# A change to a kernel

A Trainium2 kernel in raw Bass. Each change is traced through the code before it is run; then its result is given, and at the end why.

## The inputs

The reference program's inputs, by name, type and shape:

~~~text
x: float32 [32, 56, 256]
ctx_512: float32 [32, 1500, 64]
L0_attn_ln_w: float32 [256]
L0_attn_ln_b: float32 [256]
L0_attn_in_proj_W: float32 [96, 256]
L0_attn_conv_w: float32 [96, 1, 3]
L0_attn_conv_b: float32 [96]
L0_attn_x_proj_W: float32 [38, 96]
L0_attn_dt_proj_W: float32 [96, 6]
L0_attn_dt_proj_b: float32 [96]
L0_attn_A_log: float32 [96, 16]
L0_attn_D_param: float32 [96]
L0_attn_out_proj_W: float32 [256, 96]
L0_xattn_Wq: float32 [2048, 256]
L0_xattn_w_kc_q: float32 [16, 128, 192]
L0_xattn_w_kc_kv: float32 [16, 128, 64]
L0_xattn_W_qr: float32 [16, 192, 64]
L0_xattn_W_kr: float32 [16, 64, 64]
L0_xattn_Wo: float32 [256, 2048]
L0_ffn_gate_w: float32 [704, 256]
L0_ffn_up_w: float32 [704, 256]
L0_ffn_down_w: float32 [256, 704]
L0_ffn_gate_s: float32 [704]
L0_ffn_up_s: float32 [704]
L0_ffn_down_s: float32 [256]
L1_attn_Wq1: float32 [256, 256]
L1_attn_Wq2: float32 [256, 256]
L1_attn_Wk: float32 [256, 256]
L1_attn_Wv: float32 [256, 256]
L1_attn_Wlam: float32 [256, 16]
L1_attn_Wo: float32 [256, 256]
L1_xattn_Wq: float32 [256, 256]
L1_xattn_Wkv_expand: float32 [512, 64]
L1_xattn_Wout: float32 [256, 256]
L1_ffn_router_w: float32 [256, 32]
L1_ffn_router_bias: float32 [32]
L1_ffn_w_gate: float32 [32, 256, 128]
L1_ffn_w_up: float32 [32, 256, 128]
L1_ffn_w_down: float32 [32, 128, 256]
L1_ffn_sw_gate: float32 [256, 256]
L1_ffn_sw_up: float32 [256, 256]
L1_ffn_sw_down: float32 [256, 256]
~~~

## The kernel

This version passes the check below. Parts that the changes do not touch are left out, as marked.

~~~python
import numpy as np
import concourse.bass as bass
from concourse import mybir
from concourse.alu_op_type import AluOpType as ALU
F32 = mybir.dt.float32
F32R = mybir.dt.float32r
BF16 = mybir.dt.bfloat16
ACT = mybir.ActivationFunctionType
AX = mybir.AxisListType
NSEQ, S, D = 32, 56, 256
T = NSEQ * S
TILE = 2 * S
NT = T // TILE
CHUNK = 8 * S
NCH = T // CHUNK
TPC = CHUNK // TILE
KD = D // 128
EPS = 1e-5
DI, NS, DTR, KW = 96, 16, 6, 3
H = 16
# ... lines 21 to 28 left out
NE, NEX, NG, TOPG, TOPK, IE = 32, 34, 8, 4, 8, 128
# ... lines 30 to 34 left out
        self.sem, self.credit = nc.alloc_semaphore(name), credit
    def at(self, count):
        return count + self.credit
class Chain:
    def __init__(self, nc, name):
        self.sem, self.base, self.n = nc.alloc_semaphore(name), 0, 0
# ... lines 41 to 51 left out
def build(nc, a, out, stages=6):
    cursor = [((nc.sbuf_base + 63) // 64) * 64]
    def sb(name, shape, dt=F32):
        size = int(np.prod(shape[1:])) * (2 if dt == BF16 else 4)
        size = (size + 63) // 64 * 64
        h = nc.alloc_sbuf_tensor_at(name, shape, dt, offset=cursor[0])
        cursor[0] += size
        return h
    def sig(name, credit=0):
        s = Signal(nc, name, credit)
        if credit:
            rings.append(s)
        return s
    rings = []
    ps = nc.alloc_psum_tensor("ps", [128, 8, 512], F32)
    x_tok = sb("x_tok", [TILE, NT, D])
    feat_base = cursor[0]
    x_feat = sb("x_feat", [128, KD, T])
# ... lines 70 to 81 left out
    phase_base = cursor[0]
# ... lines 83 to 112 left out
    cursor[0] = phase_base
    q_all = sb("q_all", [128, H, T], F32R)
# ... lines 115 to 121 left out
    cursor[0] = xn_base
    a_rope = sb("a_rope", [HALFQ, 4, S])
    cursor[0] = m_end
# ... lines 125 to 131 left out
    cursor[0] = feat_base
    a_xlo = sb("a_xlo", [128, KD, T], F32R)
    cursor[0] = after_q
# ... lines 135 to 143 left out
    cursor[0] = feat_base
# ... lines 145 to 148 left out
    cursor[0] = after_q
# ... lines 150 to 159 left out
    f_y = sb("f_y", [TILE, 2, D])
    cursor[0] = phase_base
    n_w = sb("n_w", [128, 4, KD, D])
    n_lam = sb("n_lam", [128, KD, H])
    n_wo = sb("n_wo", [128, KD, D])
    z_wq = sb("z_wq", [128, KD, D])
    z_wkv = sb("z_wkv", [DC, 2 * D])
    z_wo = sb("z_wo", [128, KD, D])
    z_ctx = sb("z_ctx", [DC, T])
# ... lines 169 to 186 left out
    assert cursor[0] <= after_q - 4 * (H // 2) * D, "the last block's output weights lie beyond"
# ... lines 188 to 199 left out
    r_c2 = sb("r_c2", [TILE, NT, NG, NG])
    r_top = sb("r_top", [TILE, NT, 8])
    r_m = sb("r_m", [TILE, NT, NE])
    r_m2 = sb("r_m2", [TILE, NT, NE])
# ... lines 204 to 217 stand in the diff
    x_ld = sig("x_ld")
    tail_rdy = sig("tail_rdy", 2)
    tail_used = sig("tail_used", 2)
    ln_st = sig("ln_st")
# ... lines 222 to 224 left out
    xt_rdy = sig("xt_rdy")
# ... lines 226 to 253 left out
    n_sc, n_sub, n_exp, n_rr, n_p = sig("n_sc", 2), sig("n_sub"), sig("n_exp"), sig("n_rr", 2), sig("n_p")
    n_tr, n_te, n_pvm, n_ye, n_le = sig("n_tr"), sig("n_te", 1), sig("n_pvm", 2), sig("n_ye", 1), sig("n_le")
    r_mm = sig("r_mm", 2)
    r_cp, r_ex, r_sel, r_tr, r_te, r_st = (sig(n) for n in ("r_cp", "r_ex", "r_sel", "r_tr", "r_te", "r_st"))
# ... lines 258 to 264 stand in the diff
    import contextlib
    stack = contextlib.ExitStack()
    block = stack.enter_context(nc.Block())
    def turned(layer, t):
# ... lines 269 to 272 left out
    def _(sp):
        def store_result():
            for c in range(NCH):
                sp.wait_ge(xn_rdy.sem, xn_rdy.at(stages * NT + TPC * (c + 1)))
                sp.dma_start(out.rearrange("(t p) d -> p t d", p=TILE)[:, TPC * c:TPC * c + TPC, :],
                             x_tok[:, TPC * c:TPC * c + TPC, :]).then_inc(out_st.sem, 16)
# ... lines 279 to 292 left out
        with sp.Fori(0, NS // 2) as i:
            for j in range(2):
                n = 2 * i + j
                sp.wait_ge(m_dbu_rdy.sem, m_dbu_rdy.at(n - 1))
                sp.dma_start(m_bb[:, j, :], bc_dram[n].partition_broadcast(DI)).then_inc(m_bld[j].sem, 16)
                sp.wait_ge(m_hc.sem, m_hc.at(n - 1))
                sp.dma_start(m_cc[:, j, :], bc_dram[n + NS].partition_broadcast(DI)).then_inc(m_cld[j].sem, 16)
# ... lines 300 to 341 left out
        for dst, src in ((f_g[:], a["gate_T"].rearrange("(k p) n -> p k n", p=128)),
# ... lines 343 to 346 left out
                         (f_ds[:], a["down_s"].partition_broadcast(TILE))):
# ... lines 348 to 351 left out
        for k, name in enumerate(("N_Wq1", "N_Wq2", "N_Wk", "N_Wv")):
# ... lines 353 to 362 left out
            return
        sp.wait_ge(xt_rdy.sem, xt_rdy.at(4 * NT))
        for dst, src in ((r_w[:], a["router_w"].rearrange("(k p) n -> p k n", p=128)),
                         (r_b[:], a["router_bias"].partition_broadcast(TILE)),
# ... lines 367 to 386 stand in the diff
        ch = Chain(nc, "dve_chain")
        v = nc.vector
        def residual(k, t, bank, mul=1.0):
            dve.wait_ge(tail_rdy.sem, tail_rdy.at((k - 1) * NT + t + 1))
            v.scalar_tensor_tensor(x_tok[:, t, :], x_tok[:, t, :], mul, ps[0:TILE, bank, 0:D],
                                   ALU.mult, ALU.add).then_inc(tail_used.sem, 1)
            dve.wait_ge(tail_used.sem, tail_used.at((k - 1) * NT + t + 1))
            v.bn_stats(ln_stats[:, t, :], x_tok[:, t, :]).then_inc(ln_st.sem, 1)
        def norm(k):
# ... lines 396 to 398 left out
            v.tensor_tensor(ln_d[:], me, mo, ALU.subtract).then_inc(ch.sem, ch.one())
            v.tensor_tensor(ln_b[:], ve, vo, ALU.add).then_inc(ch.sem, ch.one())
            dve.wait_ge(ch.sem, ch.all())
            v.tensor_scalar(ln_mean[:], ln_a[:], 0.5, None, ALU.mult).then_inc(ch.sem, ch.one())
            v.tensor_tensor(ln_sq[:], ln_d[:], ln_d[:], ALU.mult).then_inc(ch.sem, ch.one())
            v.tensor_scalar(ln_b[:], ln_b[:], 1.0 / D, EPS, ALU.mult, ALU.add).then_inc(ch.sem, ch.one())
            dve.wait_ge(ch.sem, ch.all())
            v.scalar_tensor_tensor(ln_var[:], ln_sq[:], 0.25, ln_b[:], ALU.mult, ALU.add).then_inc(std_req.sem, 1)
# ... lines 407 to 409 left out
            for t in range(NT):
                if k == 0 and t >= 2:
                    dve.wait_ge(xt_mm.sem, xt_mm.at(t - 1))
                v.tensor_scalar(xn[:, t % 2, :] if k == 0 else x_tok[:, t, :], x_tok[:, t, :],
                                ln_mean[:, t:t + 1], ln_rstd[:, t:t + 1], ALU.subtract, ALU.mult
# ... lines 415 to 422 left out
        v.tensor_scalar(m_c[:], m_pad[:, :, 0:S], m_cw[:, 0:1], m_cb[:, 0:1], ALU.mult, ALU.add).then_inc(ch.sem, ch.one())
        dve.wait_ge(ch.sem, ch.all())
        v.scalar_tensor_tensor(m_c[:], m_pad[:, :, 1:1 + S], m_cw[:, 1:2], m_c[:], ALU.mult, ALU.add).then_inc(ch.sem, ch.one())
        dve.wait_ge(ch.sem, ch.all())
        v.scalar_tensor_tensor(m_c[:], m_pad[:, :, 2:2 + S], m_cw[:, 2:3], m_c[:], ALU.mult, ALU.add
# ... lines 428 to 433 left out
        v.tensor_scalar(m_a[:], m_a[:], -1.0, None, ALU.mult).then_inc(ch.sem, ch.one())
        dve.wait_ge(ch.sem, ch.all())
        v.tensor_tensor(m_u[:], flat_c, m_t2[:], ALU.mult).then_inc(m_silu.sem, 1)
        dve.wait_ge(m_silu.sem, m_silu.at(1))
        v.tensor_scalar(m_ud[:], m_u[:], m_dp[:, 0:1], None, ALU.mult).then_inc(m_silu.sem, 1)
# ... lines 439 to 444 left out
        v.tensor_tensor(m_t1[:], m_t1[:], m_t2[:], ALU.subtract).then_inc(m_abs.sem, 1)
# ... lines 446 to 450 left out
        v.tensor_tensor(m_t1[:], m_t1[:], m_sq[:], ALU.mult).then_inc(ch.sem, ch.one())
        dve.wait_ge(ch.sem, ch.all())
        v.tensor_tensor(m_sq[:], m_t1[:], m_t1[:], ALU.mult).then_inc(ch.sem, ch.one())
        dve.wait_ge(ch.sem, ch.all())
        v.tensor_scalar(m_ud2[:], m_sq[:], ATANH[-1], None, ALU.mult).then_inc(ch.sem, ch.one())
        for coef in ATANH[-2:0:-1]:
            dve.wait_ge(ch.sem, ch.all())
            v.scalar_tensor_tensor(m_ud2[:], m_ud2[:], coef, m_sq[:], ALU.add, ALU.mult).then_inc(ch.sem, ch.one())
        dve.wait_ge(ch.sem, ch.all())
        v.scalar_tensor_tensor(m_t1[:], m_ud2[:], ATANH[0], m_t1[:], ALU.add, ALU.mult).then_inc(ch.sem, ch.one())
# ... lines 461 to 464 left out
        v.tensor_scalar(flat_delta, m_t2[:], 0.001, None, ALU.mult).then_inc(m_dl.sem, 1)
        dve.wait_ge(m_dl.sem, m_dl.at(1))
        v.tensor_tensor(m_du[:], flat_delta, m_u[:], ALU.mult).then_inc(m_dl.sem, 1)
        with dve.Fori(0, NS // 2) as i:
            for j in range(2):
# ... lines 470 to 473 left out
                v.tensor_tensor_scan(m_h[:, j, :], m_da[:, j, :, :].rearrange("p a b -> p (a b)"), m_dbu[:, j, :],
                                     0.0, ALU.mult, ALU.add).then_inc(m_scan.sem, 1)
                dve.wait_ge(m_scan.sem, m_scan.at(n + 1))
                dve.wait_ge(m_cld[j].sem, m_cld[j].at(16 * (i + 1)))
                v.tensor_tensor(m_h[:, j, :], m_h[:, j, :], m_cc[:, j, :], ALU.mult).then_inc(m_hc.sem, 1)
        with dve.Fori(0, NT // 2) as i:
            for j in range(2):
                residual(1, 2 * i + j, TAIL[j], 2.0)
        norm(1)
        if stages < 2:
# ... lines 484 to 492 stand in the diff
            dve.wait_ge(a_prep_ev.sem, a_prep_ev.at(h + 1))
            v.tensor_tensor(a_wlo[:, j, :, :], ps[:, 6, 0:KD * DCQ].rearrange("p (k n) -> p k n", k=KD),
                            a_whi[:, j, :, :].bitcast(F32), ALU.subtract).then_inc(a_wl.sem, 1)
        for c in range(NCH):
            dve.wait_ge(a_xh.sem, a_xh.at(c + 1))
            cols = slice(CHUNK * c, CHUNK * c + CHUNK)
            v.tensor_tensor(a_xlo[:, :, cols], x_feat[:, :, cols], a_xhi[:, :, cols].bitcast(F32), ALU.subtract
# ... lines 500 to 506 stand in the diff
                    q = c % 2
                    dve.wait_ge(a_qb.sem, a_qb.at(u + 1))
                    dve.wait_ge(a_rt.sem, a_rt.at(u - 1))
                    for k, (half, tab) in enumerate(((0, 0), (1, 1), (1, 2), (0, 3))):
                        ins = v.tensor_tensor(
                            a_prod[:, q, k, :].rearrange("p (b s) -> p b s", s=S),
# ... lines 513 to 526 stand in the diff
                part = slice(4 * KP * r, 4 * KP * r + 4 * KP)
                v.tensor_tensor(b_klo[0:DC, j, part], ps[0:DC, r, 0:4 * KP], b_khi[0:DC, j, part].bitcast(F32),
                                ALU.subtract).then_inc(b_klev.sem, 1)
            for c in range(8):
# ... lines 531 to 538 left out
        def outputs(b, j):
# ... lines 540 to 545 left out
            for g in range(2):
                o = ps[0:TILE, g, 0:4 * (DC + 1)].rearrange("p (i d) -> p i d", i=4)
                v.tensor_tensor(b_ctx[:, j, 4 * g:4 * g + 4, :], o[:, :, 0:DC],
                                b_rs[:, j, 4 * g:4 * g + 4].unsqueeze(2).broadcast_to([TILE, 4, DC]), ALU.mult
# ... lines 550 to 568 left out
        with dve.Fori(0, NCH) as c:
            for b in range(FB):
                q, m = b % 2, (128 if b < 5 else 64)
                dve.wait_ge(f_sl.sem, f_sl.at(FB * c + b + 1))
                if b == 0:
                    dve.wait_ge(tail_rdy.sem, tail_rdy.at(2 * NT + 4 * c))
                v.scalar_tensor_tensor(f_h[0:m, b, :], ps[0:m, 2 + q, 0:CHUNK], f_us[0:m, b:b + 1],
                                       f_act[0:m, q, :], ALU.mult, ALU.mult).then_inc(f_hr.sem, 1)
            ch.enter(c, TPC)
            for s in range(TPC):
                t, j = TPC * c + s, s % 2
                dve.wait_ge(tail_rdy.sem, tail_rdy.at(2 * NT + t + 1))
                v.tensor_tensor(f_y[:, j, :], ps[0:TILE, TAIL[j], 0:D], f_ds[:], ALU.mult).then_inc(ch.sem, ch.one())
# ... lines 582 to 592 left out
        def softmax(base, t, j, ns):
# ... lines 594 to 610 left out
            else:
# ... lines 612 to 617 left out
                v.scalar_tensor_tensor(n_r[:, j, H:2 * H], n_r[:, j, H:2 * H], -1.0, n_l3[:, j, :],
                                       ALU.mult, ALU.mult).then_inc(n_rr.sem, 1)
# ... lines 620 to 664 left out
        step(v.tensor_tensor(c3(r_c2), c3(r_c2), r_lt[:].rearrange("p g e -> p (g e)").unsqueeze(1).broadcast_to(
            [TILE, NT, NG * NG]), ALU.mult))
# ... lines 667 to 669 left out
        step(v.tensor_tensor(r_m[:].rearrange("p t (g e) -> p (t g) e", e=4), quad,
                             f2(r_g3).unsqueeze(2).broadcast_to([TILE, NT * NG, 4]), ALU.mult))
# ... lines 672 to 678 left out
        step(v.tensor_tensor(r_m[:], r_m2[:], r_s[:], ALU.mult))
        step(v.tensor_reduce(r_den[:], r_m[:], AX.X, ALU.add))
        step(v.reciprocal(r_rden[:], r_den[:]))
        step(v.tensor_scalar(r_rden[:], r_rden[:], ROUTED_SCALE, None, ALU.mult))
        v.tensor_tensor(r_m2[:], r_m[:], r_rden[:].unsqueeze(2).broadcast_to([TILE, NT, NE]), ALU.mult
                        ).then_inc(r_sel.sem, 1)
        dve.wait_ge(xn_rdy.sem, xn_rdy.at(6 * NT))
        with dve.Fori(0, NCH) as c:
# ... lines 687 to 696 stand in the diff
    @block.scalar
    def _(act):
        copy = lambda dst, src, **kw: nc.scalar.activation(dst, src, ACT.Copy, **kw)
        ch = Chain(nc, "act_chain")
        def norm(k):
# ... lines 702 to 705 left out
            for p in range(NT // 2):
                act.wait_ge(xt_mm.sem, xt_mm.at(k * NT + 2 * p + 2))
                src = ps[:, XT[p % 2], 0:KD * 2 * TILE].rearrange("p (k n) -> p k n", k=KD)
                cols = slice(2 * TILE * p, 2 * TILE * p + 2 * TILE)
                if k == 0:
                    nc.scalar.activation(x_feat[:, 0, cols], src[:, 0, :], ACT.Identity,
                                         scale=m_lnw[:, 0:1], bias=m_lnb[:, 0:1])
                    nc.scalar.activation(x_feat[:, 1, cols], src[:, 1, :], ACT.Identity,
                                         scale=m_lnw[:, 1:2], bias=m_lnb[:, 1:2]).then_inc(xt_rdy.sem, 2)
                else:
                    copy(x_feat[:, :, cols], src).then_inc(xt_rdy.sem, 2)
# ... lines 717 to 719 left out
        for c in range(NCH):
            act.wait_ge(m_mm.sem, m_mm.at(c + 1))
            copy(m_pad[:, 8 * c:8 * c + 8, 1:1 + S],
# ... lines 723 to 728 left out
        for c in range(NCH):
            act.wait_ge(m_mm.sem, m_mm.at(NCH + c + 1))
            copy(m_dbc[:, CHUNK * c:CHUNK * c + CHUNK], ps[0:DTR + 2 * NS, c, 0:CHUNK]).then_inc(m_dbc_ev.sem, 1)
# ... lines 732 to 735 left out
        with act.Fori(0, NS // 2) as i:
            for j in range(2):
                n = 2 * i + j
                act.wait_ge(m_scan.sem, m_scan.at(n - 1))
                nc.scalar.activation(m_da[:, j, :, 1:S], m_delta[:, :, 1:S], ACT.Exp, scale=m_a[:, bass.ds(n, 1)]
                                     ).then_inc(m_da_rdy.sem, 1)
        act.wait_ge(m_ymm.sem, m_ymm.at(NS))
        with act.Fori(0, NCH) as c:
            for s in range(TPC):
                t, j = TPC * c + s, s % 2
                act.wait_ge(tail_rdy.sem, tail_rdy.at(t - 1))
                copy(m_y[:, j, :], ps[0:DI, c, TILE * s:TILE * s + TILE]).then_inc(m_yev.sem, 1)
# ... lines 748 to 750 left out
        def weights_out(pair, j):
            act.wait_ge(a_prep.sem, a_prep.at(2 * pair + j + 1))
            copy(a_whi[:, j, :, :], ps[:, 6, 0:KD * DCQ].rearrange("p (k n) -> p k n", k=KD))
            for e in range(2):
                copy(a_w2[:, j, :, e, :], ps[0:HALFQ, 7, 0:2 * DC].rearrange("p (k n) -> p k n", k=2))
            copy(w3[64 * j:64 * j + 64, pair, :], ps[64 * j:64 * j + 64, 7, 256:512]).then_inc(a_prep_ev.sem, 1)
        def queries_out(i, last):
# ... lines 758 to 768 stand in the diff
            if c == 0:
                weights_out(0, 0)
        with act.Fori(0, H // 2 - 1) as i:
            queries_out(i, False)
        queries_out(H // 2 - 1, True)
        def keys_out(nb, nj):
            if not (isinstance(nb, int) and nb == 0):
                act.wait_ge(b_st.sem, b_st.at(2 * KC * (nb - 1)))
            for r in range(3):
                act.wait_ge(b_rmm.sem, b_rmm.at(30 * nb + r + 1))
                for e in range(2):
                    ins = copy(b_khi[64 * e:64 * e + 64, nj, 4 * KP * r:4 * KP * r + 4 * KP],
                               ps[0:DC, r, 0:4 * KP])
                ins.then_inc(b_ktev.sem, 1)
        def rows_out(nb, nj):
            for r, n in enumerate((3, 3, 2)):
# ... lines 785 to 793 left out
        def sums_out(b):
            act.wait_ge(b_pv.sem, b_pv.at(KC * (b + 1)))
            if not (isinstance(b, int) and b == 0):
                act.wait_ge(b_otr.sem, b_otr.at(b))
            for g in range(2):
                copy(b_of[:, g, :], ps[0:DC + 1, 6 + g, 0:CHUNK]).then_inc(b_oev.sem, 1)
        def sequence(b, nb, nj):
            if not (isinstance(b, int) and b == 0):
# ... lines 802 to 809 left out
        copy(b_klo[64:128, :, :].rearrange("p a b -> p (a b)"),
             ident[64:128, MROW:MROW + 1].broadcast_to([64, 2 * KC * KP]))
        copy(b_q[64:128, :, :].rearrange("p a b -> p (a b)"), ident[64:128, 0:1].broadcast_to([64, 2 * NQ])
# ... lines 813 to 822 left out
        with act.Fori(0, NT // 2) as i:
            for j in range(2):
                t = 2 * i + j
                act.wait_ge(c_tr.sem, c_tr.at(t + 1))
                act.wait_ge(tail_rdy.sem, tail_rdy.at(NT + t - 1))
# ... lines 828 to 843 left out
        def queries_keys(base, t, j, ns):
# ... lines 845 to 852 left out
            copy(n_kf[:, j, :, :], ps[:, 1, 0:2 * TILE].rearrange("p (q n) -> p q n", n=TILE)).then_inc(n_ke.sem, 1)
# ... lines 854 to 857 left out
        def vals(base, t, j):
# ... lines 859 to 862 left out
            for e in range(2):
                ins = copy(vdst[:, :, :, e, HD * e:HD * e + HD], vsrc[:, :, :, e, :])
            ins.then_inc(n_ve.sem, 1)
        def turned_out(layer, t, g):
            act.wait_ge(n_tr.sem, n_tr.at(turned(layer, t) + g + 1))
            copy(n_pt[:, g, :], ps[0:S, 2 - 2 * (g % 2), 0:CHUNK]).then_inc(n_te.sem, 1)
# ... lines 869 to 872 left out
        def finish(layer, t, j, ns, ahead):
# ... lines 874 to 882 left out
            act.wait_ge(tail_rdy.sem, tail_rdy.at((3 + layer) * NT + t - 1))
            copy(n_yt[:, j, :, :], ps[:, 1, 256:256 + 2 * TILE].rearrange("p (k n) -> p k n", k=2)).then_inc(n_ye.sem, 1)
        act.wait_ge(n_zero.sem, n_zero.at(3))
        for layer, ns in ((0, 2), (1, 1)):
# ... lines 887 to 898 left out
                    finish(layer, t, j, ns, True)
                    vals(base, t + 2, j)
            finish(layer, NT - 2, 0, ns, True)
            finish(layer, NT - 1, 1, ns, False)
# ... lines 903 to 925 stand in the diff
        p = nc.gpsimd
        ch = Chain(nc, "pool_chain")
        p.memset(m_pad[:, :, 0:1], 0.0).then_inc(m_padz.sem, 1)
        p.memset(m_pad[:, :, S + 1:S + 2], 0.0).then_inc(m_padz.sem, 1)
        p.memset(m_da[:, :, :, 0:1], 0.0).then_inc(m_padz.sem, 1)
        pool.wait_ge(m_dl.sem, m_dl.at(2))
        with pool.Fori(0, NS // 2) as i:
            for j in range(2):
# ... lines 934 to 936 left out
                p.tensor_tensor(m_dbu[:, j, :], m_du[:], m_bb[:, j, :], ALU.mult).then_inc(m_dbu_rdy.sem, 1)
        if stages < 2:
            return
        with pool.Fori(0, H // 2) as i:
            for j in range(2):
                for c in range(NCH):
# ... lines 943 to 945 left out
                    p.tensor_tensor(a_rot[:, q, 0, :], a_prod[:, q, 0, :], a_prod[:, q, 1, :], ALU.subtract)
                    p.tensor_tensor(a_rot[:, q, 1, :], a_prod[:, q, 2, :], a_prod[:, q, 3, :], ALU.add
                                    ).then_inc(a_rt.sem, 1)
        def prepare(nb, nj):
# ... lines 950 to 952 left out
            p.tensor_tensor(b_tmp[:, :, 0:hd], kv[:, :, hd:DC], b_rope[:, 1, :, 0:hd], ALU.mult).then_inc(ch.sem, ch.one())
            p.tensor_tensor(b_tmp[:, :, hd:DC], kv[:, :, 0:hd], b_rope[:, 1, :, hd:DC], ALU.mult).then_inc(ch.sem, ch.one())
            pool.wait_ge(ch.sem, ch.all())
            p.tensor_tensor(kv, kv, b_rope[:, 0, :, :], ALU.mult).then_inc(ch.sem, ch.one())
            pool.wait_ge(ch.sem, ch.all())
            if not (isinstance(nb, int) and nb == 0):
                pool.wait_ge(b_pv.sem, b_pv.at(KC * (nb - 1)))
            p.tensor_tensor(b_kvr[:, nj, :, 0:DC], kv, b_tmp[:], ALU.add).then_inc(b_kvr_rdy.sem, 1)
            p.tensor_copy(b_q[0:DC, nj, :].rearrange("p (h s) -> p h s", s=S), q_all[0:DC, :, bass.ds(S * nb, S)]
# ... lines 962 to 981 left out
        def stationary(base, t, j, ns):
            pool.wait_ge(n_vp.sem, n_vp.at(base + t - 1))
            if ns == 2:
                p.tensor_copy(n_xf[:, j, :, :], x_feat[:, :, bass.ds(TILE * t, TILE)]).then_inc(n_xfr.sem, 1)
            else:
                p.tensor_copy(n_xf[0:DC, j, 0, :], z_ctx[:, bass.ds(TILE * t, TILE)]).then_inc(n_xfr.sem, 1)
            pool.wait_ge(n_ke.sem, n_ke.at(base + t + 1))
            pool.wait_ge(n_sc.sem, n_sc.at(base + t - 1))
            for half in range(2):
                for e in range(2):
                    ins = p.tensor_tensor(n_km[:, j, 2 * half + e, :, :],
                                          n_kf[:, j, half, S * e:S * e + S].unsqueeze(1).broadcast_to([128, 8, S]),
                                          n_hm[:].unsqueeze(2).broadcast_to([128, 8, S]), ALU.mult)
            ins.then_inc(n_kmr.sem, 1)
        def weigh(base, t, j, ns):
            pool.wait_ge(n_rr.sem, n_rr.at(base + t + 1))
            e4 = n_e[:, j, 0:2 * ns * CHUNK].rearrange("p (h k) -> p h k", k=S)
            p.tensor_tensor(e4, e4, n_r[:, j, 0:ns * H].unsqueeze(2).broadcast_to([TILE, ns * H, S]), ALU.mult
                            ).then_inc(n_p.sem, 1)
        for layer, ns in ((0, 2), (1, 1)):
# ... lines 1002 to 1004 left out
            if layer == 0:
                pool.wait_ge(xt_rdy.sem, xt_rdy.at(4 * NT))
# ... lines 1007 to 1018 left out
        pool.wait_ge(xt_rdy.sem, xt_rdy.at(6 * NT))
        p.memset(e_z[:], 0.0).then_inc(e_zr.sem, 1)
        with pool.Fori(0, NT // 2) as i:
            for j in range(2):
# ... lines 1023 to 1036 stand in the diff
        def take_waits():
            pe.sem_inc(pe_passed.sem, 1)
        def norm(k):
            if k == stages:
                return
            for t in range(NT):
                pe.wait_ge(xn_rdy.sem, xn_rdy.at(k * NT + t + 1))
                if t >= 4 or k:
                    pe.wait_ge(xt_rdy.sem, xt_rdy.at(k * NT + t - t % 2 - 2))
# ... lines 1046 to 1053 left out
        for c in range(NCH):
            pe.wait_ge(xt_rdy.sem, xt_rdy.at(TPC * (c + 1)))
            for k in range(KD):
                ins = mm(ps[0:DI, c, 0:CHUNK], m_in[:, k, :], x_feat[:, k, CHUNK * c:CHUNK * c + CHUNK],
# ... lines 1058 to 1061 left out
        for c in range(NCH):
            mm(ps[0:DTR + 2 * NS, c, 0:CHUNK], m_xp[:], m_u[:, CHUNK * c:CHUNK * c + CHUNK],
               start=True, stop=True).then_inc(m_mm.sem, 1)
        for c in range(NCH):
            pe.wait_ge(m_dbc_ev.sem, m_dbc_ev.at(c + 1))
            mm(ps[0:DI, 4 + c, 0:CHUNK], m_dt[:], m_dbc[0:DTR, CHUNK * c:CHUNK * c + CHUNK],
               start=True, stop=True).then_inc(m_mm.sem, 1)
        pe.wait_ge(m_silu.sem, m_silu.at(2))
        for c in range(NCH):
            mm(ps[0:DI, c, 0:CHUNK], ident[0:DI, 0:DI], m_ud[:, CHUNK * c:CHUNK * c + CHUNK],
               start=True, stop=False, skip_group_check=True)
        def add_state(n, j, last):
            pe.wait_ge(m_hc.sem, m_hc.at(n + 1))
            for c in range(NCH):
                ins = mm(ps[0:DI, c, 0:CHUNK], ident[0:DI, 0:DI], m_h[:, j, CHUNK * c:CHUNK * c + CHUNK],
                         start=False, stop=last, skip_group_check=True)
# ... lines 1078 to 1084 left out
        with pe.Fori(0, NT // 2) as i:
            for j in range(2):
# ... lines 1087 to 1089 left out
                mm(ps[0:TILE, TAIL[j], 0:D], m_y[:, j, :], m_out[:], start=True, stop=True).then_inc(tail_rdy.sem, 1)
# ... lines 1091 to 1093 left out
        pe.wait_ge(xt_rdy.sem, xt_rdy.at(2 * NT))
        def join(pair, j):
# ... lines 1096 to 1098 left out
            for k in range(KD):
                mm(ps[:, 6, DCQ * k:DCQ * k + DCQ], a_wq[:, j, 128 * k:128 * k + 128], a_wkq[:, j, :],
                   start=True, stop=True)
            for k in range(2):
                mm(ps[0:HALFQ, 7, DC * k:DC * k + DC], a_wqr[:, j, HALFQ * k:HALFQ * k + HALFQ], a_wkr[:, j, :],
                   start=True, stop=True)
            mm(ps[64 * j:64 * j + 64, 7, 256:512], a_wkv[:, j, :], a_wo[:, j, :], start=True, stop=True
               ).then_inc(a_prep.sem, 1)
        def latent(i, j, c):
# ... lines 1108 to 1111 left out
            cols = slice(CHUNK * c, CHUNK * c + CHUNK)
            for half in range(2):
                rows = slice(HALFQ * half, HALFQ * half + HALFQ)
                parts = [(w[:, j, k, rows], x[:, k, cols]) for k in range(KD)
                         for w, x in ((a_whi, a_xhi), (a_whi, a_xlo), (a_wlo, a_xhi))]
# ... lines 1117 to 1144 stand in the diff
            take_waits()
            for r in range(3):
                for q in range(4):
                    ins = nc.tensor.transpose(ps[0:DC, r, KP * q:KP * q + KP], b_kvr[:, nj, 4 * r + q, 0:DC],
                                              ident[0:KP, 0:KP])
                ins.then_inc(b_rmm.sem, 1)
        def row_scores(nb, nj, i, outputs_before):
            pe.wait_ge(b_q_rdy.sem, b_q_rdy.at(nb + 1))
            for r in range(3):
# ... lines 1154 to 1159 left out
                mm(ps[0:TILE, r, 0:4 * KP], b_q[0:MROW, nj, TILE * i:TILE * i + TILE],
# ... lines 1161 to 1170 left out
        def maxima_rows(nb, nj):
            pe.wait_ge(b_mxc.sem, b_mxc.at(nb + 1))
            for r, n in enumerate((3, 3, 2)):
                for q in range(n):
                    ins = mm(ps[0:1, r, TILE * q:TILE * q + TILE], b_mx[:, nj, 3 * r + q:3 * r + q + 1],
                             ident[0:TILE, 0:TILE], start=True, stop=True)
                ins.then_inc(b_rmm.sem, 1)
        def key_scores(b, j, c):
            for g in range(2):
                pe.wait_ge(b_exp.sem, b_exp.at(2 * KC * b + 2 * c + g - 2))
                bank = ps[0:KP, 3 + (2 * c + g) % 3, 0:CHUNK]
                mm(bank, b_khi[:, j, KP * c:KP * c + KP],
                   q_all[:, 8 * g:8 * g + 8, bass.ds(S * b, S)], start=True, stop=False)
                mm(bank, b_klo[:, j, KP * c:KP * c + KP],
# ... lines 1185 to 1193 left out
        def sequence(b, j, nb, first=False):
# ... lines 1195 to 1223 left out
        with pe.Fori(0, NT // 2) as i:
# ... lines 1225 to 1232 left out
            for j in range(2):
# ... lines 1234 to 1239 left out
                ins.then_inc(tail_rdy.sem, 1)
# ... lines 1241 to 1243 left out
        pe.wait_ge(xt_rdy.sem, xt_rdy.at(3 * NT))
        pe.wait_ge(w_ld[2].sem, w_ld[2].at(7 * 16))
        with pe.Fori(0, NCH) as c:
# ... lines 1247 to 1258 left out
            for s in range(TPC):
                pe.wait_ge(tail_used.sem, tail_used.at(2 * NT + TPC * c + s - 1))
# ... lines 1261 to 1264 left out
                ins.then_inc(tail_rdy.sem, 1)
# ... lines 1266 to 1317 left out
        def attend(layer, t, j, ahead):
# ... lines 1319 to 1354 left out
            for k in range(KD):
                ins = mm(ps[0:TILE, 7, 0:D], n_yt[:, j, k, :], wo[:, k, :], start=k == 0, stop=k == KD - 1)
            ins.then_inc(tail_rdy.sem, 1)
# ... lines 1358 to 1360 left out
        for layer, ns in ((0, 2), (1, 1)):
# ... lines 1362 to 1364 left out
            pe.wait_ge(xt_rdy.sem, xt_rdy.at((4 + layer) * NT))
# ... lines 1366 to 1384 left out
        with pe.Fori(0, NT // 2) as i:
            for j in range(2):
                t = 2 * i + j
                pe.wait_ge(r_cp.sem, r_cp.at(t + 1))
                for k in range(KD):
                    ins = mm(ps[0:TILE, 0, bass.ds(NE * t, NE)], r_xf[:, j, k, :], r_w[:, k, :],
# ... lines 1391 to 1393 left out
        for c in range(NCH):
            for s in range(TPC):
                ins = nc.tensor.transpose(ps[0:NE, c, TILE * s:TILE * s + TILE], r_m2[:, TPC * c + s, :],
                                          ident[0:TILE, 0:TILE])
# ... lines 1398 to 1420 stand in the diff
                mm(ps[:, 4 + g, 0:CHUNK], e_z[:, 0:128], e_z[:], start=True, stop=False, skip_group_check=True)
            gate_up(0, 0)
            with pe.Fori(0, NEX // 2 - 1) as i:
# ... lines 1424 to 1427 left out
            gate_up(NEX - 1, 1)
            down(NEX - 2, 0)
            down(NEX - 1, 1, True)
            pe.wait_ge(e_yev.sem, e_yev.at(2 * (c + 1)))
            for s in range(TPC):
                pe.wait_ge(tail_used.sem, tail_used.at(5 * NT + TPC * c + s - 1))
                for g in range(2):
                    ins = nc.tensor.transpose(ps[0:TILE, 6 + s % 2, 128 * g:128 * g + 128],
                                              e_y[:, g, TILE * s:TILE * s + TILE], ident[:])
                ins.then_inc(tail_rdy.sem, 1)
# ... lines 1438 to 1443 left out
def _tables():
    sq, cq = _rope(S, DCQ)
    ropeq = np.stack([cq[:, :HALFQ].T, sq[:, :HALFQ].T, cq[:, HALFQ:].T, sq[:, HALFQ:].T], axis=1)
# ... lines 1447 to 1450 left out
    return {"c_ident": np.eye(128, dtype=np.float32),
# ... lines 1452 to 1455 left out
            "c_ones": np.ones((NEX - NE, T), np.float32)}
# ... lines 1457 to 1498 left out
~~~

## The check

Each version is built for the chip and then run in the instruction-level simulator with its race detector on. The run must end, and the outputs must be finite and agree with the reference within bounds. A version can fail by a data race, a semaphore race, a deadlock, NaN or inf, wrong values, a read of memory that it has not written, or a refusal by the build. The simulator fills memory that was never written with NaN and refuses most reads of bytes that still belong to an earlier tile.

## Change 1, to the kernel above

~~~diff
--- before.py
+++ after.py
@@ -204,14 +204,24 @@
     r_den = sb("r_den", [TILE, NT])
     r_rden = sb("r_rden", [TILE, NT])
     r_wt = sb("r_wt", [NEX, T])
+    cursor[0] = phase_base
+    e_xhi = sb("e_xhi", [128, KD, T], F32R)
     e_wgu = sb("e_wgu", [128, 2, 2 * D])
     e_wd = sb("e_wd", [128, 2, D])
+    e_guhi = sb("e_guhi", [128, 2, 2 * D], F32R)
+    e_gulo = sb("e_gulo", [128, 2, 2 * D], F32R)
+    e_dhi = sb("e_dhi", [128, 2, D], F32R)
+    e_dlo = sb("e_dlo", [128, 2, D], F32R)
     e_tw = sb("e_tw", [128, 2, CHUNK])
     e_act = sb("e_act", [128, 2, CHUNK])
-    e_aw = sb("e_aw", [128, 2, CHUNK])
+    e_up = sb("e_up", [128, 2, CHUNK])
     e_h = sb("e_h", [128, 2, CHUNK])
+    e_hhi = sb("e_hhi", [128, 2, CHUNK], F32R)
+    e_hlo = sb("e_hlo", [128, 2, CHUNK], F32R)
     e_z = sb("e_z", [1, CHUNK])
     e_y = sb("e_y", [128, 2, CHUNK])
+    cursor[0] = feat_base
+    e_xlo = sb("e_xlo", [128, KD, T], F32R)
     bc_dram = nc.dram_tensor("bc_rows", (2 * NS, T), F32, kind="Internal").ap()
     ctx_dram = nc.dram_tensor("ctx_rows", (T, H, DC), F32, kind="Internal").ap()
     rw_dram = nc.dram_tensor("route_rows", (NEX, T), F32, kind="Internal").ap()
@@ -258,7 +268,10 @@
     e_ld = [sig(f"e_ld{j}") for j in range(2)]
     e_tld = [sig(f"e_tld{j}") for j in range(2)]
     e_dld = [sig(f"e_dld{j}") for j in range(2)]
-    e_gu, e_sl, e_awr, e_hr, e_dn = sig("e_gu", 2), sig("e_sl", 2), sig("e_awr", 2), sig("e_hr", 2), sig("e_dn", 2)
+    e_xh, e_xl = sig("e_xh"), sig("e_xl")
+    e_guh, e_gul, e_dh, e_dl = sig("e_guh"), sig("e_gul"), sig("e_dh"), sig("e_dl")
+    e_gu, e_sl, e_upr, e_hr, e_dn = sig("e_gu", 2), sig("e_sl", 2), sig("e_upr", 2), sig("e_hr", 2), sig("e_dn", 2)
+    e_hh, e_hl = sig("e_hh"), sig("e_hl", 2)
     e_yev, e_zr = sig("e_yev", 1), sig("e_zr")
     pe_passed = sig("pe_passed")
     out_st = sig("out_st")
@@ -367,20 +380,35 @@
                          (r_lt[:], a["c_lower"].partition_broadcast(TILE))):
             sp.dma_start(dst, src).then_inc(w_ld[5].sem, 16)
         sp.dma_start(r_wt[NE:NEX, :], a["c_ones"]).then_inc(w_ld[5].sem, 16)
+        def load_weights(c, e, j):
+            u = NEX * c + e
+            if not isinstance(u, int):
+                sp.wait_ge(e_gul.sem, e_gul.at(u - 1))
+            sp.dma_start(e_wgu[:, j, :], a["W_exp"][e][:, 0:2 * D]).then_inc(e_ld[j].sem, 16)
+            if not isinstance(u, int):
+                sp.wait_ge(e_dl.sem, e_dl.at(u - 1))
+            sp.dma_start(e_wd[:, j, :], a["W_exp"][e][:, 2 * D:3 * D]).then_inc(e_dld[j].sem, 16)
+        def load_routing(c, e, j):
+            sp.wait_ge(e_upr.sem, e_upr.at(NEX * c + e - 1))
+            sp.dma_start(e_tw[:, j, :], rw_dram[e, bass.ds(CHUNK * c, CHUNK)].partition_broadcast(128)
+                         ).then_inc(e_tld[j].sem, 16)
+        sp.wait_ge(xt_rdy.sem, xt_rdy.at(6 * NT))
+        for j in range(2):
+            load_weights(0, j, j)
         sp.wait_ge(r_te.sem, r_te.at(NCH))
         sp.dma_start(rw_dram, r_wt[:]).then_inc(r_st.sem, 16)
         sp.wait_ge(r_st.sem, r_st.at(16))
-        with sp.Fori(0, NCH) as c:
+        for j in range(2):
+            load_routing(0, j, j)
+        with sp.Fori(1, NEX // 2) as i:
+            for j in range(2):
+                load_routing(0, 2 * i + j, j)
+                load_weights(0, 2 * i + j, j)
+        with sp.Fori(1, NCH) as c:
             with sp.Fori(0, NEX // 2) as i:
                 for j in range(2):
-                    u = NEX * c + 2 * i + j
-                    sp.wait_ge(e_gu.sem, e_gu.at(u - 1))
-                    sp.dma_start(e_wgu[:, j, :], a["W_exp"][2 * i + j][:, 0:2 * D]).then_inc(e_ld[j].sem, 16)
-                    sp.wait_ge(e_awr.sem, e_awr.at(u - 1))
-                    sp.dma_start(e_tw[:, j, :], rw_dram[2 * i + j, bass.ds(CHUNK * c, CHUNK)].partition_broadcast(128)
-                                 ).then_inc(e_tld[j].sem, 16)
-                    sp.wait_ge(e_dn.sem, e_dn.at(u - 1))
-                    sp.dma_start(e_wd[:, j, :], a["W_exp"][2 * i + j][:, 2 * D:3 * D]).then_inc(e_dld[j].sem, 16)
+                    load_routing(c, 2 * i + j, j)
+                    load_weights(c, 2 * i + j, j)
         store_result()
     @block.vector
     def _(dve):
@@ -484,9 +512,9 @@
             return
         dve.wait_ge(w_ld[1].sem, w_ld[1].at(16))
         def query_rest(i, v_):
-            j, c = v_ // NCH, v_ % NCH
+            j, c = v_ // NCH % 2, v_ % NCH
             dve.wait_ge(a_qhi.sem, a_qhi.at(8 * i + v_ + 1))
-            rest = q_all[64:128, 2 * i + j, CHUNK * c:CHUNK * c + CHUNK]
+            rest = q_all[64:128, 2 * i + v_ // NCH, CHUNK * c:CHUNK * c + CHUNK]
             v.tensor_tensor(rest, ps[64:128, 4 + c % 2, 0:CHUNK], rest.bitcast(F32), ALU.subtract
                             ).then_inc(a_qev.sem, 1)
         def weights_rest(h, j):
@@ -500,7 +528,7 @@
                             ).then_inc(a_xl.sem, 1)
             if c == 0:
                 weights_rest(0, 0)
-        def rotate(i, last):
+        def rotate(i, first=False, last=False):
             for j in range(2):
                 for c in range(NCH):
                     u = 8 * i + 4 * j + c
@@ -513,14 +541,16 @@
                             ps[0:HALFQ, 2 * q + half, 0:CHUNK].rearrange("p (b s) -> p b s", s=S),
                             a_rope[:, tab, :].unsqueeze(1).broadcast_to([HALFQ, 8, S]), ALU.mult)
                     ins.then_inc(a_pr.sem, 1)
-                    if c == 2 and not (last and j == 1):
+                    if j or c > 1 or not first:
+                        query_rest(i, 4 * j + c - 2)
+                    if c == 1 and not (last and j == 1):
                         weights_rest(2 * i + j + 1, 1 - j)
-                    if j or c:
-                        query_rest(i, 4 * j + c - 1)
-            query_rest(i, 7)
-        with dve.Fori(0, H // 2 - 1) as i:
-            rotate(i, False)
-        rotate(H // 2 - 1, True)
+        rotate(0, first=True)
+        with dve.Fori(1, H // 2 - 1) as i:
+            rotate(i)
+        rotate(H // 2 - 1, last=True)
+        query_rest(H // 2 - 1, 6)
+        query_rest(H // 2 - 1, 7)
         def maxima(b, j, done=None):
             for r in range(3):
                 dve.wait_ge(b_ktev.sem, b_ktev.at(3 * b + r + 1))
@@ -687,10 +717,18 @@
             with dve.Fori(0, NEX // 2) as i:
                 for j in range(2):
                     u = NEX * c + 2 * i + j
-                    dve.wait_ge(e_awr.sem, e_awr.at(u + 1))
-                    dve.wait_ge(e_dn.sem, e_dn.at(u - 1))
-                    v.tensor_tensor(e_h[:, j, :], e_aw[:, j, :], ps[:, 2 + j, 0:CHUNK], ALU.mult
-                                    ).then_inc(e_hr.sem, 1)
+                    dve.wait_ge(e_gu.sem, e_gu.at(u + 1))
+                    dve.wait_ge(e_tld[j].sem, e_tld[j].at(8 * (u - j) + 16))
+                    dve.wait_ge(e_hr.sem, e_hr.at(u - 1))
+                    v.tensor_tensor(e_up[:, j, :], ps[:, 2 + j, 0:CHUNK], e_tw[:, j, :], ALU.mult
+                                    ).then_inc(e_upr.sem, 1)
+                    dve.wait_ge(e_sl.sem, e_sl.at(u + 1))
+                    dve.wait_ge(e_upr.sem, e_upr.at(u + 1))
+                    dve.wait_ge(e_hl.sem, e_hl.at(u - 1))
+                    v.tensor_tensor(e_h[:, j, :], e_up[:, j, :], e_act[:, j, :], ALU.mult).then_inc(e_hr.sem, 1)
+                    dve.wait_ge(e_hh.sem, e_hh.at(u + 1))
+                    v.tensor_tensor(e_hlo[:, j, :], e_h[:, j, :], e_hhi[:, j, :].bitcast(F32), ALU.subtract
+                                    ).then_inc(e_hl.sem, 1)
             for s in range(TPC):
                 residual(6, TPC * c + s, 6 + s % 2)
         norm(6)
@@ -758,11 +796,12 @@
             for j in range(2):
                 for c in range(NCH):
                     u = 8 * i + 4 * j + c
+                    if c == 0 and not (last and j == 1):
+                        weights_out(i + j, 1 - j)
                     act.wait_ge(a_qq.sem, a_qq.at(u + 1))
                     copy(q_all[:, 2 * i + j, CHUNK * c:CHUNK * c + CHUNK], ps[:, 4 + c % 2, 0:CHUNK]
                          ).then_inc(a_qhi.sem, 1)
-                    if c == 0 and not (last and j == 1):
-                        weights_out(i + j, 1 - j)
+        act.wait_ge(xt_rdy.sem, xt_rdy.at(2 * NT))
         for c in range(NCH):
             cols = slice(CHUNK * c, CHUNK * c + CHUNK)
             copy(a_xhi[:, :, cols], x_feat[:, :, cols]).then_inc(a_xh.sem, 1)
@@ -903,23 +942,54 @@
             norm(4 + layer)
         if stages < 6:
             return
+        def gate_up_leading(u, j):
+            act.wait_ge(e_ld[j].sem, e_ld[j].at(8 * (u - j) + 16))
+            act.wait_ge(e_gu.sem, e_gu.at(u - 1))
+            copy(e_guhi[:, j, :], e_wgu[:, j, :]).then_inc(e_guh.sem, 1)
+        def down_leading(u, j):
+            act.wait_ge(e_dld[j].sem, e_dld[j].at(8 * (u - j) + 16))
+            act.wait_ge(e_dn.sem, e_dn.at(u - 1))
+            copy(e_dhi[:, j, :], e_wd[:, j, :]).then_inc(e_dh.sem, 1)
+        def expert(u, j, last=False):
+            act.wait_ge(e_gu.sem, e_gu.at(u + 1))
+            act.wait_ge(e_hr.sem, e_hr.at(u - 1))
+            nc.scalar.activation(e_act[:, j, :], ps[:, j, 0:CHUNK], ACT.Silu).then_inc(e_sl.sem, 1)
+            if not last:
+                gate_up_leading(u + 2, j)
+            act.wait_ge(e_hr.sem, e_hr.at(u + 1))
+            act.wait_ge(e_dn.sem, e_dn.at(u - 1))
+            copy(e_hhi[:, j, :], e_h[:, j, :]).then_inc(e_hh.sem, 1)
+            if not (last and j == 1):
+                down_leading(u + 1, 1 - j)
+        def outputs_out(c):
+            act.wait_ge(e_dn.sem, e_dn.at(NEX * (c + 1)))
+            act.wait_ge(tail_rdy.sem, tail_rdy.at(5 * NT + TPC * c))
+            for g in range(2):
+                copy(e_y[:, g, :], ps[:, 4 + g, 0:CHUNK]).then_inc(e_yev.sem, 1)
+        act.wait_ge(xt_rdy.sem, xt_rdy.at(6 * NT))
+        for c in range(NCH):
+            cols = slice(CHUNK * c, CHUNK * c + CHUNK)
+            copy(e_xhi[:, :, cols], x_feat[:, :, cols]).then_inc(e_xh.sem, 1)
+        gate_up_leading(0, 0)
+        gate_up_leading(1, 1)
+        down_leading(0, 0)
         act.wait_ge(r_mm.sem, r_mm.at(NT))
         nc.scalar.activation(r_m[:].rearrange("p a b -> p (a b)"), ps[0:TILE, 0, :], ACT.Exp, scale=-1.0
                              ).then_inc(r_ex.sem, 1)
         for c in range(NCH):
             act.wait_ge(r_tr.sem, r_tr.at(c + 1))
             copy(r_wt[0:NE, CHUNK * c:CHUNK * c + CHUNK], ps[0:NE, c, 0:CHUNK]).then_inc(r_te.sem, 1)
-        with act.Fori(0, NCH) as c:
+        with act.Fori(0, NCH - 1) as c:
             with act.Fori(0, NEX // 2) as i:
                 for j in range(2):
-                    u = NEX * c + 2 * i + j
-                    act.wait_ge(e_gu.sem, e_gu.at(u + 1))
-                    act.wait_ge(e_awr.sem, e_awr.at(u - 1))
-                    nc.scalar.activation(e_act[:, j, :], ps[:, j, 0:CHUNK], ACT.Silu).then_inc(e_sl.sem, 1)
-            act.wait_ge(e_dn.sem, e_dn.at(NEX * (c + 1)))
-            act.wait_ge(tail_rdy.sem, tail_rdy.at(5 * NT + TPC * c))
-            for g in range(2):
-                copy(e_y[:, g, :], ps[:, 4 + g, 0:CHUNK]).then_inc(e_yev.sem, 1)
+                    expert(NEX * c + 2 * i + j, j)
+            outputs_out(c)
+        with act.Fori(0, NEX // 2 - 1) as i:
+            for j in range(2):
+                expert(NEX * (NCH - 1) + 2 * i + j, j)
+        for j in range(2):
+            expert(NEX * NCH - 2 + j, j, last=True)
+        outputs_out(NCH - 1)
         norm(6)
     @block.gpsimd
     def _(pool):
@@ -1023,14 +1093,27 @@
                 t = 2 * i + j
                 pool.wait_ge(r_mm.sem, r_mm.at(t - 1))
                 p.tensor_copy(r_xf[:, j, :, :], x_feat[:, :, bass.ds(TILE * t, TILE)]).then_inc(r_cp.sem, 1)
-        with pool.Fori(0, NCH) as c:
-            with pool.Fori(0, NEX // 2) as i:
-                for j in range(2):
-                    u = NEX * c + 2 * i + j
-                    pool.wait_ge(e_sl.sem, e_sl.at(u + 1))
-                    pool.wait_ge(e_tld[j].sem, e_tld[j].at(8 * (u - j) + 16))
-                    pool.wait_ge(e_hr.sem, e_hr.at(u - 1))
-                    p.tensor_tensor(e_aw[:, j, :], e_act[:, j, :], e_tw[:, j, :], ALU.mult).then_inc(e_awr.sem, 1)
+        for c in range(NCH):
+            pool.wait_ge(e_xh.sem, e_xh.at(c + 1))
+            cols = slice(CHUNK * c, CHUNK * c + CHUNK)
+            p.tensor_tensor(e_xlo[:, :, cols], x_feat[:, :, cols], e_xhi[:, :, cols].bitcast(F32), ALU.subtract
+                            ).then_inc(e_xl.sem, 1)
+        def gate_up_rest(u, j):
+            pool.wait_ge(e_guh.sem, e_guh.at(u + 1))
+            p.tensor_tensor(e_gulo[:, j, :], e_wgu[:, j, :], e_guhi[:, j, :].bitcast(F32), ALU.subtract
+                            ).then_inc(e_gul.sem, 1)
+        def down_rest(u, j):
+            pool.wait_ge(e_dh.sem, e_dh.at(u + 1))
+            p.tensor_tensor(e_dlo[:, j, :], e_wd[:, j, :], e_dhi[:, j, :].bitcast(F32), ALU.subtract
+                            ).then_inc(e_dl.sem, 1)
+        gate_up_rest(0, 0)
+        gate_up_rest(1, 1)
+        down_rest(0, 0)
+        with pool.Fori(0, NEX * NCH // 2 - 1) as i:
+            for j in range(2):
+                gate_up_rest(2 * i + j + 2, j)
+                down_rest(2 * i + j + 1, 1 - j)
+        down_rest(NEX * NCH - 1, 1)
     @block.tensor
     def _(pe):
         mm = nc.tensor.matmul
@@ -1117,28 +1200,30 @@
                 for n, (w, x) in enumerate(parts):
                     ins = mm(ps[0:HALFQ, 2 * q + half, 0:CHUNK], w, x, start=n == 0, stop=n == len(parts) - 1)
             ins.then_inc(a_qb.sem, 1)
-        def query(i, j, c):
-            u, q = 8 * i + 4 * j + c, c % 2
+        def query(i, v_):
+            u, j, q = 8 * i + v_, v_ // NCH % 2, v_ % 2
             pe.wait_ge(a_rt.sem, a_rt.at(u + 1))
             pe.wait_ge(a_qev.sem, a_qev.at(u - 1))
             for half in range(2):
                 ins = mm(ps[:, 4 + q, 0:CHUNK], a_w2[:, j, half, :, :].rearrange("p e d -> p (e d)"),
                          a_rot[:, q, half, :], start=half == 0, stop=half == 1)
             ins.then_inc(a_qq.sem, 1)
-        def two_heads(i, last):
+        def two_heads(i, first=False, last=False):
             for u in range(2 * NCH):
                 latent(i, u // NCH, u % NCH)
-                if u:
-                    query(i, (u - 1) // NCH, (u - 1) % NCH)
+                if u >= 2 or not first:
+                    query(i, u - 2)
                 if u == 1:
                     join(i, 1)
                 if u == NCH + 1 and not last:
                     join(i + 1, 0)
-            query(i, 1, NCH - 1)
         join(0, 0)
-        with pe.Fori(0, H // 2 - 1) as i:
-            two_heads(i, False)
-        two_heads(H // 2 - 1, True)
+        two_heads(0, first=True)
+        with pe.Fori(1, H // 2 - 1) as i:
+            two_heads(i)
+        two_heads(H // 2 - 1, last=True)
+        query(H // 2 - 1, 6)
+        query(H // 2 - 1, 7)
         def key_transposes(nb, nj):
             pe.wait_ge(b_kvr_rdy.sem, b_kvr_rdy.at(nb + 1))
             pe.wait_ge(b_row.sem, b_row.at(3 * nb))
@@ -1398,23 +1483,28 @@
             ins.then_inc(r_tr.sem, 1)
         pe.wait_ge(r_te.sem, r_te.at(NCH))
         pe.wait_ge(e_zr.sem, e_zr.at(1))
+        pe.wait_ge(e_xl.sem, e_xl.at(NCH))
         with pe.Fori(0, NCH) as c:
             def gate_up(e, j):
                 u = NEX * c + e
-                pe.wait_ge(e_ld[j].sem, e_ld[j].at(8 * (u - j) + 16))
+                pe.wait_ge(e_gul.sem, e_gul.at(u + 1))
                 pe.wait_ge(e_sl.sem, e_sl.at(u - 1))
-                pe.wait_ge(e_hr.sem, e_hr.at(u - 1))
+                pe.wait_ge(e_upr.sem, e_upr.at(u - 1))
                 for w in range(2):
-                    for k in range(KD):
-                        ins = mm(ps[:, 2 * w + j, 0:CHUNK], e_wgu[:, j, D * w + 128 * k:D * w + 128 * k + 128],
-                                 x_feat[:, k, bass.ds(CHUNK * c, CHUNK)], start=k == 0, stop=k == KD - 1)
+                    cols = [slice(D * w + 128 * k, D * w + 128 * k + 128) for k in range(KD)]
+                    parts = [(m[:, j, cols[k]], x[:, k, bass.ds(CHUNK * c, CHUNK)]) for k in range(KD)
+                             for m, x in ((e_guhi, e_xhi), (e_guhi, e_xlo), (e_gulo, e_xhi))]
+                    for n, (m, x) in enumerate(parts):
+                        ins = mm(ps[:, 2 * w + j, 0:CHUNK], m, x, start=n == 0, stop=n == len(parts) - 1)
                 ins.then_inc(e_gu.sem, 1)
             def down(e, j, last=False):
-                pe.wait_ge(e_dld[j].sem, e_dld[j].at(8 * (NEX * c + e - j) + 16))
-                pe.wait_ge(e_hr.sem, e_hr.at(NEX * c + e + 1))
+                pe.wait_ge(e_dl.sem, e_dl.at(NEX * c + e + 1))
+                pe.wait_ge(e_hl.sem, e_hl.at(NEX * c + e + 1))
                 for g in range(2):
-                    ins = mm(ps[:, 4 + g, 0:CHUNK], e_wd[:, j, 128 * g:128 * g + 128], e_h[:, j, :],
-                             start=False, stop=last, skip_group_check=True)
+                    parts = ((e_dhi, e_hhi), (e_dhi, e_hlo), (e_dlo, e_hhi))
+                    for n, (m, h) in enumerate(parts):
+                        ins = mm(ps[:, 4 + g, 0:CHUNK], m[:, j, 128 * g:128 * g + 128], h[:, j, :],
+                                 start=False, stop=last and n == 2, skip_group_check=True)
                 ins.then_inc(e_dn.sem, 1)
             pe.wait_ge(e_yev.sem, e_yev.at(2 * c))
             for g in range(2):
~~~

### Trace

1. Hunks in order.
- Allocation: the `e_*` block restarts at `phase_base`; new F32R `e_xhi`, `e_guhi/lo`, `e_dhi/lo`, `e_hhi/lo`; `e_up` replaces `e_aw`; `e_xlo` lies at `feat_base`, over `x_feat`.
- Signals: new `e_xh`, `e_xl`, `e_guh`, `e_gul`, `e_dh`, `e_dl`, `e_hh` (credit 0); `e_upr`, `e_hl` (credit 2).
- SP: weight and routing loads split; experts 0 and 1 peeled.
- DVE `query_rest`: accepts negative `v_`.
- DVE `rotate`: lag 2; `weights_rest` at `c == 1`.
- DVE experts: `e_up`, `e_h`, `e_hlo`; banks 2, 3.
- ACT `queries_out`: `weights_out` before the copy; a wait on `xt_rdy`.
- ACT experts: high-part copies, Silu from banks 0, 1.
- Pool: `e_xlo`, `e_gulo`, `e_dlo`; the `e_aw` loop and its waits go.
- PE `query`, `two_heads`: lag 2.
- PE `gate_up`, `down`: three products per term.

2. Negative indices. For `v_ = -2`: `-2 // 4 = -1`, PE's `j = 1`, `q = 0`, `c = 2`, head `2i-1`, `u = 8i-2`. For `v_ = -1`: `c = 3`, `q = 1`. Trip `i = 0` with `first` covers units 0..5, trip 1 covers 6..13, trip 7 covers 54..61, and the tails add 62 and 63. All 64 units occur once on PE and on DVE.

3. Can `weights_out` overwrite `a_w2` or `a_whi` slot `1-j` while head `h-1` still uses it? `join(i, 1)` at `u == 1` follows `query(i, -1)`, the last query of head `2i-1`; `join(i + 1, 0)` at `u == 5` follows `query(i, 3)`. The Trainium skill, "PSUM — Partial Sum Buffer", states that matmuls start and complete in program order, so `a_prep` covers those reads. `act.wait_ge(a_prep.sem, a_prep.at(2 * pair + j + 1))` asks 2i+2 and 2i+3, which match. `a_wlo` follows through `a_prep_ev`.

4. A cycle from the moved `weights_out`? ACT waits for the join of head h+1 before copying unit (h,0). That join follows query (h-1,3), which needs `a_qev` of (h-1,1), fed by an earlier ACT copy. DVE's `weights_rest(h+1)` follows `query_rest` of (h-1,3), whose `a_qhi` comes before `weights_out` on ACT. No cycle among printed waits. The waits in `join`, `latent` and Pool's rotation are left out.

5. Placement. The new block is 14336 + 4096 + 2048 + 8192 + 4096 + 6·3584 + 1792 + 3584 = 59648 bytes from `phase_base`, below `q_all`'s 114688. The first writers there, SP, ACT and Pool's memset of `e_z`, each wait `xt_rdy.at(6 * NT)` = 96, which follows norm 5. Where the `r_*` tiles start is left out.

6. SP reloads. For u = 2, `e_gul.at(1)` means `gate_up_rest(0)` is done, itself behind `e_guh`, so both readers of `e_wgu[:, 0]` are finished. `e_dl.at(u - 1)` does the same for `e_wd`, and `e_upr.at(u - 1)` for `e_tw`. u = 0, 1 are ints and skip the uncredited waits. `8 * (u - j) + 16` gives 16, 16, 32, 32, up to 1088 at u = 135; one DMA per semaphore is in flight.

7. Expert slot reuse, writer at u against readers at u-2.
- `e_guhi`: `e_gu.at(u - 1)`; `e_gulo` through `e_guh`.
- `e_dhi`: `e_dn.at(u - 1)`; `e_dlo` through `e_dh`.
- `e_act`, `e_up`: `e_hr.at(u - 1)`.
- `e_h`: `e_hl.at(u - 1)`, which lies behind `e_hh`.
- `e_hhi`: `e_dn.at(u - 1)`, which lies behind `e_hl`; `e_hlo` through `e_hh.at(u + 1)`.
- Banks j and 2+j: `e_sl.at(u - 1)`, `e_upr.at(u - 1)`; ACT and DVE read different banks.
Each of these has its line.

8. Progress. ACT issues gate-high 0, 1, down-high 0, then per expert u: Silu u, gate-high u+2, `e_hhi` u, down-high u+1. Pool's order gate 2, down 1, gate 3, down 2 matches. Gate-high 2 needs SP's load, gated by `e_upr` real count 1, which needs only `gate_up(0)` and routing 0. At u = 33, down-high 34 waits real `e_dn` 33, and `down(32)` needs `e_hl` of unit 32, already produced. `outputs_out(0)` needs `down(33)`, whose `e_dl` 34 comes from expert 32. At the end Pool's loop has 67 trips: gate up to 135, down up to 134, plus `down_rest(135, 1)`; ACT's `last` trips skip gate-high and keep down-high 135. Counts are 136 on every engine signal raised once per expert. The middle of PE's loop is left out.

9. Operands and first reads. Pool's new instructions touch SBUF only; DVE's `e_up` has one PSUM input. Both matmul operands are F32R, 128 by 448 columns, inside one bank. Six products in `gate_up` run `start` at n = 0 per bank; `down` accumulates on the zeroing matmul. PE reads `e_xlo` and `e_xhi` only after `e_xl.at(NCH)`. The dropped lo·lo term is small, and `e_up * e_act` is the old product regrouped.

10. Who still reads `x_feat` when Pool overwrites it as `e_xlo`? ACT's copy of chunk c is covered by `pool.wait_ge(e_xh.sem, e_xh.at(c + 1))`. The other reader is Pool's `p.tensor_copy(r_xf[:, j, :, :], x_feat[:, :, bass.ds(TILE * t, TILE)])`. Its last wait, at t = 15, is `r_mm.at(14)`: router matmuls 0..13 are done, hence copies 0..13. Chunks 0 to 2 (columns 0..1343, tiles 0..11) are therefore ordered. Chunk 3 writes columns 1344..1791; copies 14 and 15 read columns 1568..1791.

11. Does any wait cover copies 14 and 15? The only wait before the chunk 3 write is `e_xh.at(4)`. ACT raises it after `xt_rdy` 96 and before its `r_mm.at(NT)` wait, so it carries nothing from `r_cp`. Pool waits on neither `r_cp` nor `r_mm` there. The Trainium skill, "GPSIMD Engine Reference", warns that a Pool instruction's completion gates only what waits on its semaphore and does not hold back the next one. It also says that a core moves on after its own share, and both accesses here stay on the same partitions, which lowers the risk to values. The semaphore order is still missing: a read and a later write of the same bytes, joined by queue position alone. Elsewhere the kernel closes this shape with a wait, as in `pool.wait_ge(ch.sem, ch.all())` before `kv` is rewritten.

12. Weighing. No deadlock, illegal operand or unwritten read follows from the printed lines. The gap of step 11 exists on every schedule and ranks first; an overlap with `r_*` rests on unseen lines and is not counted. The forecast is a data race on the `x_feat`/`e_xlo` bytes of chunk 3, with a pass as the alternative if Pool's queue order is accepted for a write after a read.

Verdict before the run: it fails with a data race (chance of passing: 42 in 100).

### Result

The version failed with a data race.

~~~text
RaceCondition: Single-core race (core 0)
WRITE(e_xlo_190) without proper synchronization with prior op READ(x_feat_50) which is Pool instruction #530, but this WRITE is only synchronized with Pool instructions through #529.
Prior Instruction I-4197 :  PL TensorCopy out=[dt.float32@r_xf_159_set:[[448, 128], [1, 224]]] in=[dt.float32@x_feat_50_set:R[Pool_tmp_4202][[3584, 128], [1792, 2], [1, 112]]]  update:S[r_cp]++1
Current Instruction I-4223 :  PL TensorTensor wait:S[e_xh]>=4 out=[dt.float32r@e_xlo_190_set+1344:[[3584, 128], [1792, 2], [1, 448]]] in=[dt.float32@x_feat_50_set+1344:[[3584, 128], [1792, 2], [1, 448]], dt.float32@e_xhi_175_set+1344:[[3584, 128], [1792, 2], [1, 448]]] op=AluOpType.subtract  update:S[e_xl]++1
~~~

## Trying a fix

Steps 10 and 11 found it: the prior READ, #530, is the even copy 14 into `r_xf` slot 0, and `r_mm.at(14)` reaches only copy 13, #529. The current WRITE at +1344 is chunk 3, with only `e_xh` >= 4. Pool must wait for all 16 counts of `r_cp`.

~~~diff
--- before.py
+++ after.py
@@ -1094,4 +1094,5 @@
                 pool.wait_ge(r_mm.sem, r_mm.at(t - 1))
                 p.tensor_copy(r_xf[:, j, :, :], x_feat[:, :, bass.ds(TILE * t, TILE)]).then_inc(r_cp.sem, 1)
+        pool.wait_ge(r_cp.sem, r_cp.at(NT))
         for c in range(NCH):
             pool.wait_ge(e_xh.sem, e_xh.at(c + 1))
~~~

`r_cp` has no credit and gains one per copy, so `at(NT)` is 16 and covers copies 14 and 15 before any `e_xlo` write. Those copies need router matmuls only up to 14, which need nothing from `e_xl`, so no cycle arises. No tile moves. The remaining risk is a second fault hidden by this one, mainly an overlap of the moved `e_*` block with `r_*` tiles on left-out lines. Chance of passing: 84 in 100.

The patched version passed the check.

The patched version passed; it was not run on a chip. It confirms that the wait on all 16 counts of `r_cp` closes the race, and shows no deadlock and no fault from an `r_*` overlap behind it. The patch adds the missing semaphore order and keeps the whole change. Chunks 0 to 2, whose tiles were already covered, now wait for copies 14 and 15 too. The printed lines show no other place to mend.

## Why change 1 failed

The deciding rule comes from the message: a Pool write after an earlier Pool instruction's read of the same bytes needs proper synchronization with it, by a wait or an explicit drain. Before the change the expert stage only read `x_feat`.

The checker is stricter than the Trainium skill, "GPSIMD Engine Reference", which warns of reads of partitions that a different core wrote. Here both instructions span partitions 0..127, each core keeps its own 16 and moves on only after its share, so likely only the checker objects; not run on a chip.

The trace in hindsight. Steps 10 and 11 decided it, with copies 0..13 covered and `e_xh.at(4)` the only wait before the chunk 3 write.

Step 9 is false in "Both matmul operands are F32R, 128 by 448 columns": the stationary operand is 128 by 128, and only the moving one has 448 columns.

The result settles step 12's doubt: the checker does not accept Pool's queue order for a write after a read. Steps 4, 5 and 8 rested on left-out lines (`join`, `latent`, the start of `r_*`, PE's loop). The patched version passes, so the check found no deadlock there and no fault from an `r_*` overlap; that the tiles lie apart is not shown.

To carry over. When a new tensor is placed over a live one, list every earlier reader of those bytes, those on the writing engine's own queue included, and count which of them the waits really cover. A lagging ring wait such as `at(t - 1)` leaves the last two trips uncovered.
